# A change to a kernel

A Trainium2 kernel in raw Bass. Each change is traced through the code before it is run; then its result is given, and at the end why.

## The inputs

The reference program's inputs, by name, type and shape:

~~~text
x: float32 [4, 512, 256]
ctx_1024: float32 [4, 512, 256]
mask_Bx1xS2_ik0: int32 [4, 1, 512]
mask_BxSxS2_ik0: int32 [4, 512, 512]
L0_attn_Wq: float32 [256, 256]
L0_attn_bq: float32 [256]
L0_attn_Wk: float32 [256, 256]
L0_attn_bk: float32 [256]
L0_attn_Wv: float32 [256, 256]
L0_attn_bv: float32 [256]
L0_xattn_Wq: float32 [256, 256]
L0_xattn_bq: float32 [256]
L0_xattn_Wk: float32 [256, 256]
L0_xattn_bk: float32 [256]
L0_xattn_Wv: float32 [256, 256]
L0_xattn_bv: float32 [256]
L0_ffn_Wr: float32 [256, 8]
L0_ffn_br: float32 [8]
L0_ffn_W1: float32 [8, 256, 512]
L0_ffn_b1: float32 [8, 512]
L0_ffn_W2: float32 [8, 512, 256]
L0_ffn_b2: float32 [8, 256]
L1_attn_Wq: float32 [256, 256]
L1_attn_Wk: float32 [256, 256]
L1_attn_Wv: float32 [256, 256]
L1_attn_Wo: float32 [256, 256]
L1_xattn_Wq: float32 [256, 256]
L1_xattn_bq: float32 [256]
L1_xattn_Wk: float32 [256, 256]
L1_xattn_bk: float32 [256]
L1_xattn_Wv: float32 [256, 256]
L1_xattn_bv: float32 [256]
L1_xattn_Wo: float32 [256, 256]
L1_xattn_bo: float32 [256]
L1_ffn_Wqkv: float32 [6, 256, 3072]
L1_ffn_q_scale: float32 [6, 64]
L1_ffn_k_scale: float32 [6, 64]
L1_ffn_Wo: float32 [6, 1024, 256]
L1_ffn_ln_g: float32 [6, 256]
L1_ffn_ln_b: float32 [6, 256]
L1_ffn_W1: float32 [6, 256, 1364]
L1_ffn_b1: float32 [6, 1364]
L1_ffn_W2: float32 [6, 682, 256]
L1_ffn_b2: float32 [6, 256]
~~~

## The kernel

This version passes the check below. Parts that the changes do not touch are left out, as marked.

~~~python
from contextlib import ExitStack, contextmanager
import concourse.bass as bass
from concourse import mybir
P = 128
F32 = mybir.dt.float32
ALU = mybir.AluOpType
ACT = mybir.ActivationFunctionType
AX = mybir.AxisListType
PSUM_BANKS = 8
BANK = 512
LOWEST = -3.0e38
LN_EPS = 1e-5
MASKED = -1.0e30
class Psum:
    def __init__(self, shared, first=0, previous=None, single=False):
        self.first, self.previous, self.single = first, previous, single
        self.tensor, self.filled, self.drained = shared["psum"], shared["filled"], shared["drained"]
        self.earlier = shared["contents"]
        self.bank, self.number, self.per = {}, {}, [0] * PSUM_BANKS
    def fill(self, key, bank):
        assert key not in self.bank, key
        self.bank[key], self.number[key] = bank, self.per[bank] + 1
        self.per[bank] += 1
    def finish(self, shared, iterations):
        shared["contents"] = [n + iterations * m for n, m in zip(self.earlier, self.per)]
    def ap(self, key):
        return self.tensor[:, self.bank[key], :]
    def sem_filled(self, key):
        return self.filled[self.bank[key]]
    def sem_drained(self, key):
        return self.drained[self.bank[key]]
    def start(self, key, it):
        b = self.bank[key]
        return it * self.per[b] + (self.earlier[b] - self.first * self.per[b])
    def before(self, key, it):
        return self.start(key, it) + (self.number[key] - 1)
    def last_time(self, key, it):
        assert self.earlier[self.bank[key]] + self.number[key] > self.per[self.bank[key]]
        return self.start(key, it) + (self.number[key] - self.per[self.bank[key]])
    def count(self, key, it):
        return self.start(key, it) + self.number[key]
    def in_last_body(self, key, it):
        if key not in self.previous.bank:
            return None
        b = self.previous.bank[key]
        if self.single:
            return self.previous.count(key, it - 1)
        assert b == self.bank[key]
        assert self.per[b] - self.number[key] == self.previous.per[b] - self.previous.number[key]
        return self.count(key, it - 1)
class MlpStageWeights:
    PARTS = (0, 4, 2, 1, 3, 5)
    def __init__(self, nc, ctx, shared, w, tabs):
        L, D, QKV = w["Wqkv"].shape
        INNER, HID, TB, DH = QKV // 3, w["W2"].shape[1], 4, 64
        KC, OC, HC = D // P, INNER // P, -(-HID // P)
        HREM = HID - (HC - 1) * P
        def sb(name, shape):
            return ctx.enter_context(nc.sbuf_tensor("f_" + name, shape, F32, side="right"))
        def sem(name):
            return shared["sems"].enter_context(nc.semaphore("f_" + name))
# ... lines 62 to 79 left out
    def load_first(self, sp):
        sp.dma_start(self.rope[:], self.tabs["rope"]).then_inc(self.consts, 16)
        band, W = self.tabs["band"], P // 2
        sp.dma_start(self.band[0:W, :, 0:W], band[0:W, :, P:P + W]).then_inc(self.consts, 16)
        sp.dma_start(self.band[0:W, :, W:P], band[0:W, :, W:P]).then_inc(self.consts, 16)
        sp.dma_start(self.band[W:P], band[W:P, :, P:2 * P]).then_inc(self.consts, 16)
        self.load_scales(sp, 0)
        for i in self.PARTS:
            self.load_part(sp, 0, i)
        self.load_wo(sp, 0)
    def place_mlp(self, nc, ctx):
        _, KC, _ = self.wqkv.shape
        D = self.wo.shape[2]
        self.w1 = ctx.enter_context(nc.sbuf_tensor("f_w1", [P, KC, (2 * self.HC - 1) * P], F32))
        self.w2 = ctx.enter_context(nc.sbuf_tensor("f_w2", [P, self.HC, D], F32))
    def load_scales(self, sp, l):
        for i, name in enumerate(("q_scale", "q_swap", "k_scale", "k_swap")):
            sp.dma_start(self.qks[:, i, :], self.source[name][l].partition_broadcast(P)).then_inc(self.qks_landed, 16)
    def load_part(self, sp, l, i):
        cols = slice(i * self.HALF, (i + 1) * self.HALF)
        sp.dma_start(self.wqkv[:, :, cols], self.source["Wqkv"][l].rearrange("(c p) n -> p c n", p=P)[:, :, cols]
                     ).then_inc(self.qkv_landed[i], 16)
    def load_wo(self, sp, l):
        sp.dma_start(self.wo[:], self.source["Wo"][l].rearrange("(c p) n -> p c n", p=P)).then_inc(self.wo_landed, 16)
    def load_w1(self, sp, l):
        w = self.source
        source, full, W = w["W1"][l].rearrange("(c p) n -> p c n", p=P), (self.HC - 1) * P, P // 2
# ... lines 107 to 116 left out
    def load_w2(self, sp, l):
        w, full = self.source, (self.HC - 1) * P
        sp.dma_start(self.w2[:, 0:self.HC - 1, :],
                     w["W2"][l][0:full].rearrange("(c p) n -> p c n", p=P)).then_inc(self.w2_landed, 16)
        for row in (0, P // 2):
            sp.dma_start(self.w2[row:row + self.HREM, self.HC - 1, :], w["W2"][l][full:self.HID]
                         ).then_inc(self.w2_landed, 16)
            sp.dma_start(self.w2[row + self.HREM:row + self.HREM + 1, self.HC - 1, :],
                         w["b2"][l].partition_broadcast(1)).then_inc(self.w2_landed, 16)
def stage_l1_ffn(nc, shared, weights, before, out):
    ident, x_all = shared["ident"], shared["x"]
    w = weights.source
    L, D, QKV = w["Wqkv"].shape
    INNER = QKV // 3
    HID = w["W2"].shape[1]
    H, DH = 16, 64
    WINDOW = W = 64
    TB = 4
    NB = x_all.shape[1] // TB
    KC = D // P
    OC = INNER // P
    HC = -(-HID // P)
    HREM = HID - (HC - 1) * P
    HALF = INNER // 2
    G = H // 4
    QK_SCALE = 8.0
    PARTS = weights.PARTS
    with ExitStack() as ctx:
        def sb(name, shape):
            return ctx.enter_context(nc.sbuf_tensor("f_" + name, shape, F32))
        def sem(name):
            return shared["sems"].enter_context(nc.semaphore("f_" + name))
# ... lines 149 to 161 left out
        qT = sb("qT", [P, H // 2, P])
        kT = sb("kT", [P, H // 2, TB * P])
# ... lines 164 to 185 left out
        saved = sem("saved")
        tab_ready = sem("tab_ready")
        sq_ready = sem("sq_ready")
        rot_ready = sem("rot_ready")
        rope_done = sem("rope_done")
        ss_ready = sem("ss_ready")
        ssm_ready = sem("ssm_ready")
        rn_ready = sem("rn_ready")
        qk_ready = sem("qk_ready")
        nb_ready = sem("nb_ready")
        exp_ready = sem("exp_ready")
        rs_ready = sem("rs_ready")
        prob_ready = sem("prob_ready")
        part_weights, qks_weights, wo_weights = weights.qkv_landed, weights.qks_landed, weights.wo_landed
        w1_weights, w2_weights = weights.w1_landed, weights.w2_landed
        xs_ready = sem("xs_ready")
        stat_ready = sem("stat_ready")
        mv_ready = sem("mv_ready")
        eps_ready = sem("eps_ready")
# ... lines 205 to 217 left out
        N = G * TB
        NQ = 4 * TB
        ITS = L * NB
        ORDER = {0: 0, 2: 1, 1: 2, 3: 3}
        def heads(ap):
            return ap.rearrange("p (h d) -> p h d", d=DH)
        def body():
            def of(m):
                return -1 if m < 0 else 0
            for n in range(N):
                t, g = divmod(n, G)
                ahead, nxt = ((t + 2) % TB, int(t >= 2)), ((t + 1) % TB, int(t == TB - 1))
                def project(i):
                    return ("qkv", ahead[1], ahead[0], i)
                def rotate(i):
                    return ("rot", ahead[1], ahead[0], i)
                if n == N - 1:
                    yield ("f1b", -1)
                yield ("s", 0, n)
                yield ("pt", of(n - 2), n - 2)
                yield ("r", of(n - 1), n - 1)
                if g == 0:
                    yield from [("tr", 0, t, 1, n), project(0), ("tr", 0, t, 3, n), project(4)]
                elif g == 1:
                    yield from [("norm", nxt[1], nxt[0]), rotate(0), project(2)]
                    if n == 9:
                        yield ("xnt", -1, 0)
                    yield project(1)
                elif g == 2:
                    yield from [("tr", nxt[1], nxt[0], 0, n), rotate(2), rotate(1), project(3),
                                ("tr", nxt[1], nxt[0], 2, n)]
                else:
                    yield from [rotate(3), ("pow", ahead[1], ahead[0]), project(5)]
                yield from {
                    1: [("f2", -2, 0), ("f2", -2, 1)], 3: [("wo", -1, 3)],
                    4: [("tab", 1, 0)], 5: [("f2", -2, 2), ("f2", -2, 3)], 6: [("sum", -2)],
                    7: [("xt", 1, 0), ("wo", 0, 0), ("xt", 1, 1), ("ln", -1)], 8: [("end", -2), ("xn", -1)], 9: [("xnt", -1, 1)],
                    10: [("f1g", -1, 0), ("f1g", -1, 1)], 11: [("f1a", -1, 0), ("f1a", -1, 1), ("wo", 0, 1)],
                    12: [("tab", 1, 1), ("f1g", -1, 2), ("f1g", -1, 3)], 13: [("f1a", -1, 2), ("f1a", -1, 3)],
                    14: [("f1g", -1, 4), ("f1p", -1)],
                    15: [("f1a", -1, 4), ("wo", 0, 2)]}.get(n, ())
                yield ("e", 0, n)
                yield ("pv", of(n - 3), n - 3)
        full = list(body())
        banks, ring = {}, {"p": 0, "t": 0}
        for step in full:
            kind = step[0]
            if kind in ("xt", "xnt", "tr", "pt"):
                banks[step] = 2 + ring["t"] % 2
                ring["t"] += 1
            elif kind == "s":
                for i in range(2):
                    banks[step + (i,)] = 4 + i
            elif kind == "pv" and step[2] % 2 == 0:
                banks[("o",) + step[1:]] = 7
            elif kind in ("qkv", "wo", "f2", "f1g", "f1a", "f1p"):
                banks[step] = (0, 1, 6)[ring["p"] % 3]
                ring["p"] += 1
        def present(step, it):
            j = it + step[1]
            return 0 <= j < ITS and (step[0] not in ("sum", "end") or j >= ITS - NB)
        phases, ps = [], None
        for first, end in ((it, it + 1) for it in range(-1, ITS + 2)):
            ps = Psum(shared, first, ps, True)
            steps = [step for step in full if present(step, first)]
            for key, bank in banks.items():
# ... lines 284 to 287 left out
        def wait_filled(eng, ps, key, it):
            eng.wait_ge(ps.sem_filled(key), ps.count(key, it))
        def wait_drained(eng, ps, key, it):
            eng.wait_ge(ps.sem_drained(key), ps.count(key, it))
        def wait_drained_in_last_body(eng, ps, key, it):
            n = ps.in_last_body(key, it)
            if n is not None:
                eng.wait_ge(shared["drained"][ps.previous.bank[key]], n)
        def out_key(m):
            return ("o", -1 if m < 0 else 0, m - m % 2)
        def tile(it, t):
            return it % NB * TB + t
        def key_blocks(ap, t, half):
            blocks = ap.rearrange("p (k j) -> p k j", j=W)
            if half:
                return blocks[:, 2 * t:2 * t + 2, :]
            if t:
                return blocks[:, 2 * t - 1:2 * t + 1, :][:, ::-1, :]
            return blocks[:, 0:2 * TB:2 * TB - 1, :]
# ... lines 307 to 309 left out
        def _(sp):
            def announce(landed, each_load, l):
                sp.wait_ge(landed, (l * NB + 1) * each_load)
                sp.sem_inc(landed, (NB - 1) * each_load)
            def copy_near(ps, it, off, t):
                wait_drained(sp, ps, ("qkv", off, t, 5), it)
                sp.dma_start(v_near[0:W, t, :], v[0:W, t, :]).then_inc(near_ready[t], 16)
                if t + 1 < TB:
                    sp.dma_start(v_near[W:P, t + 1, :], v[W:P, t, :]).then_inc(near_ready[t + 1], 16)
            def shift(ps, it, b):
                at = (b - 1) % NB * TB
                wait_drained(sp, ps, ("wo", -1, TB - 1), it)
                sp.dma_start(xs[1:P, :, :], x_all[0:P - 1, at:at + TB, P:D]).then_inc(xs_ready, 16)
                sp.dma_start(xs[0:1, 1:TB, :], x_all[P - 1:P, at:at + TB - 1, P:D]).then_inc(xs_ready, 16)
            def load_old(n):
                if n:
                    sp.wait_ge(old_added, n)
                sp.dma_start(entering[:], before[:, n * TB:(n + 1) * TB, :]).then_inc(old_landed, 16)
            def one_body(ps, it, b, l, loads):
                def has(step):
                    return step[0] in [s[0] for s in full] and any(s == step for s in steps)
# ... lines 331 to 385 left out
        def _(pe):
            def transposes(key, it, parts):
                pe.wait_ge(ps.sem_drained(key), ps.before(key, it))
                for n, (slot, src) in enumerate(parts):
                    mm = nc.tensor.transpose(ps.ap(key)[:, slot * P:(slot + 1) * P], src, ident[:])
                mm.then_inc(ps.sem_filled(key), 1)
            pe.wait_ge(pads, 1)
            for steps, ps, it, _ in phases:
                for step in steps:
# ... lines 395 to 410 left out
                                                  start=c == 0, stop=c == KC - 1)
                        mm.then_inc(ps.sem_filled(step), 1)
                    elif kind == "tr":
                        t, i = step[2:4]
                        if i < 2:
                            pe.wait_ge(rope_done, (it + off) * NQ + 4 * t + ORDER[i] + 1)
                        else:
                            pe.wait_ge(qk_ready, (it + off) * 2 * TB + 2 * t + i - 1)
                        transposes(step, it, [(n, raw[:, (4 * t + i) % 8, n * P:(n + 1) * P]) for n in range(4)])
                    elif kind == "s":
                        t, g = divmod(step[2], G)
                        if g == 0:
                            for i in (0, 2):
                                if t:
                                    wait_drained(pe, ps, ("tr", 0, t, i, step[2] - 2), it)
                                else:
                                    wait_drained_in_last_body(pe, ps, ("tr", 1, t, i, N - 2), it)
                        if g == 2:
                            for i in (1, 3):
                                wait_drained(pe, ps, ("tr", 0, t, i, step[2] - 2), it)
                        for i in range(2):
                            key = step + (i,)
                            pe.wait_ge(ps.sem_drained(key), ps.before(key, it))
                        for n in range(2):
                            for half in range(2):
                                for i in range(2):
                                    key = step + (i,)
                                    rows = slice(i * DH, (i + 1) * DH)
                                    asks = slice(half * W, (half + 1) * W)
                                    mm = nc.tensor.matmul(ps.ap(key)[asks, n * P:(n + 1) * P],
                                                          qT[rows, 2 * g + n, asks],
                                                          key_blocks(kT[rows, 2 * g + n, :], t, half),
                                                          start=True, stop=True)
                                    if n == half == 1:
                                        mm.then_inc(ps.sem_filled(key), 1)
                    elif kind == "pt":
                        m = step[2]
                        pe.wait_ge(prob_ready, it * N + m + 1)
                        transposes(step, it, [(n, prob[:, (4 * m + n) % 16, :]) for n in range(4)])
                    elif kind == "pv":
                        m = step[2]
                        t, g = divmod(m % N, G)
                        if m % 2 == 0:
                            pe.wait_ge(ps.sem_drained(out_key(m)), ps.before(out_key(m), it))
                        if g == 0:
                            pe.wait_ge(near_ready[t], (it + off + 1) * (32 if t else 16))
                        if m >= -2:
                            wait_drained(pe, ps, ("pt", off, m), it)
                            out = ps.ap(out_key(m))
                        else:
                            wait_drained_in_last_body(pe, ps, ("pt", 0, m + N), it)
                            out = ps.previous.ap(out_key(m + N))
                        for i in range(2):
                            pair = 2 * g + i
                            for half in range(2):
                                for n in range(2):
                                    h = 2 * pair + n
                                    at = (2 * i + n) * P + half * W
                                    mm = nc.tensor.matmul(
                                        out[n * DH:(n + 1) * DH,
                                            pair % 4 * P + half * W:pair % 4 * P + (half + 1) * W],
                                        (v if half else v_near)[:, t, h * DH:(h + 1) * DH],
                                        pT[:, m % 2, at:at + W],
                                        start=True, stop=True, skip_group_check=True)
                        if m % 2 == 1:
                            mm.then_inc(shared["filled"][7], 1)
# ... lines 477 to 531 left out
        def evacuate_probs(eng, copy, ps, step, it):
            wait_filled(eng, ps, step, it)
            copy(pT[:, step[2] % 2, :], ps.ap(step)).then_inc(ps.sem_drained(step), 1)
        @block.scalar
        def _(act):
            act.wait_ge(pads, 1)
            for steps, ps, it, _ in phases:
                for step in steps:
# ... lines 540 to 553 left out
                    elif kind == "tr":
# ... lines 555 to 557 left out
                        n = 4 * (i % 2)
                        dst = qT[:, n:n + 4, :] if i < 2 else kT[:, n:n + 4, t * P:(t + 1) * P]
                        nc.scalar.copy(dst, src).then_inc(ps.sem_drained(step), 1)
                    elif kind == "e":
# ... lines 562 to 566 left out
                            ex = nc.scalar.activation(pr, pr, ACT.Exp, bias=nb[:, t % 2, h:h + 1],
                                                      scale=rq8[:, t, h:h + 1],
                                                      accum_out=sums[:, t % 2, h:h + 1])
                        ex.then_inc(exp_ready, 1)
                    elif kind == "pt" and step[2] % 2 == 0:
                        evacuate_probs(act, nc.scalar.copy, ps, step, it)
                    elif kind == "pv" and step[2] % 2 == 1:
                        m = step[2]
                        g = m % G
                        if m >= -2:
                            out, n = ps.ap(out_key(m)), ps.count(out_key(m), it)
                        else:
                            out, n = ps.previous.ap(out_key(m + N)), ps.in_last_body(out_key(m + N), it)
                        act.wait_ge(shared["filled"][7], n)
                        nc.scalar.copy(oT[:, 4 * (g // 2):4 * (g // 2) + 4, :],
                                       out.rearrange("p (n q) -> p n q", q=P)).then_inc(shared["drained"][7], 1)
                    elif kind == "xnt":
                        c = step[2]
                        if c == 0:
                            act.wait_ge(w1_weights, (it + off + 1) * 128)
                        wait_filled(act, ps, step, it)
                        nc.scalar.activation(xnT[:, c, :], ps.ap(step), ACT.Identity, bias=ln_b[:, c:c + 1],
# ... lines 589 to 599 left out
        def _(dve):
            def evac(out, in_):
                return nc.vector.tensor_copy(out, in_)
# ... lines 603 to 613 left out
            for steps, ps, it, _ in phases:
                for step in steps:
# ... lines 616 to 642 left out
                    elif kind == "norm":
# ... lines 644 to 646 left out
                        for i in range(2, 4):
                            dve.wait_ge(rope_done, (it + off) * NQ + 4 * t + ORDER[i] + 1)
                            k = heads(raw[:, (4 * t + i) % 8, :])
                            norm = rn[:, t % 2, 8 * i:8 * i + 8].unsqueeze(2).broadcast_to([P, 8, DH])
                            nc.vector.tensor_tensor(k, k, norm, ALU.mult).then_inc(qk_ready, 1)
                    elif kind == "s":
                        n = step[2]
                        t, g = divmod(n, G)
                        if n >= 2:
                            old = ("pt", -1 if n < 4 else 0, n - 4)
                            if old in ps.bank:
                                wait_filled(dve, ps, old, it)
                        else:
                            old = ("pt", 0, N + n - 4)
                            seen = ps.in_last_body(old, it)
                            if seen is not None:
                                dve.wait_ge(shared["filled"][ps.previous.bank[old]], seen)
                        for i in range(2):
                            key = step + (i,)
                            wait_filled(dve, ps, key, it)
                            for j in range(2):
                                h = 4 * g + 2 * j + i
                                red = nc.vector.tensor_tensor_reduce(
                                    prob[:, (4 * n + 2 * j + i) % 16, :],
                                    ps.ap(key)[:, j * P:(j + 1) * P],
                                    band[:, min(t, 1), :], 1.0, LOWEST, ALU.add, ALU.max,
                                    mx[:, t % 2, h:h + 1])
                            red.then_inc(ps.sem_drained(key), 1)
                        for i in range(2):
                            wait_drained(dve, ps, step + (i,), it)
                        nc.vector.scalar_tensor_tensor(
                            out=nb[:, t % 2, 4 * g:4 * g + 4], in0=mx[:, t % 2, 4 * g:4 * g + 4], scalar=-1.0,
                            in1=rq8[:, t, 4 * g:4 * g + 4], op0=ALU.mult, op1=ALU.mult).then_inc(nb_ready, 1)
                    elif kind == "pt" and step[2] % 2 == 1:
                        evacuate_probs(dve, evac, ps, step, it)
                    elif kind == "r":
                        m = step[2]
                        t, g = divmod(m % N, G)
                        dve.wait_ge(exp_ready, it * N + m + 1)
# ... lines 686 to 810 left out
def stage_wide(nc, shared, w_self, w_cross, rope, load_later):
    ident, x_all = shared["ident"], shared["x"]
    D = x_all.shape[2]
    TB = 4
    NB = x_all.shape[1] // TB
    S = TB * P
    KC = D // P
    BODIES = 2 * NB
    SCALE = (128.0 ** -0.5, float(D) ** -0.5)
    with ExitStack() as ctx:
        def sb(name, shape, dt=F32):
            return ctx.enter_context(nc.sbuf_tensor(f"w_{name}", shape, dt))
        def sem(name):
            return shared["sems"].enter_context(nc.semaphore(f"w_{name}"))
        xT = sb("xT", [P, KC, S])
        srcT = sb("srcT", [P, KC, S])
        qT = sb("qT", [P, 2, KC, S])
        kT = sb("kT", [P, 2, KC, S])
# ... lines 829 to 858 left out
        def body():
            early = {0: [("xt", 1, 0), ("xt", 1, 1)], 1: [("q", 1, 1)], 2: [("k", 1, 1)], 3: [("v", 1, 1)]}
            late = {0: [("q", 1, 0)], 1: [("k", 1, 0)], 2: [("v", 1, 0)], 3: []}
            for n in range(TB):
                off = -1 if n == 0 else 0
                yield from [("s", 0, n), ("max", 0, n), ("pt", off, n - 1), ("e", 0, n), *early[n],
                            ("pv", off, n - 1), *late[n]]
                if n == 1:
                    yield from [("ln", -1), ("bias", 1)]
                if n == 2:
                    yield ("norm", -1)
                if n == 3:
                    yield ("mask", 1)
        full = list(body())
        banks, ring = {}, 0
        for step in full:
# ... lines 875 to 884 left out
        def cross(j):
            return j >= NB
        def present(step, it):
            j = it + step[1]
            return 0 <= j < BODIES and (cross(j) or step[0] != "mask")
        phases, ps = [], None
        for it in range(-1, BODIES + 1):
# ... lines 892 to 898 left out
        def tile(j, t):
            return j % NB * TB + t
        def wait_filled(eng, ps, key, it):
            eng.wait_ge(ps.sem_filled(key), ps.count(key, it))
        def wait_drained(eng, ps, key, it):
            eng.wait_ge(ps.sem_drained(key), ps.count(key, it))
        def wait_filled_in_last_body(eng, ps, key, it):
            n = ps.in_last_body(key, it)
            if n is not None:
                eng.wait_ge(shared["filled"][banks[key]], n)
        def wait_drained_in_last_body(eng, ps, key, it):
            n = ps.in_last_body(key, it)
            if n is not None:
                eng.wait_ge(shared["drained"][banks[key]], n)
        def wait_filled_two_ago(eng, ps, kind, n, it):
            if n >= 1:
                key = (kind, -1 if n == 1 else 0, n - 2)
                if key in ps.bank:
                    wait_filled(eng, ps, key, it)
            else:
                wait_filled_in_last_body(eng, ps, (kind, 0, TB - 2), it)
        def wait_probs(eng, ps, it, n):
            if cross(it - (n < 0)):
                eng.wait_ge(exp_ready, (it - NB) * TB + n + 1)
            elif n < 0:
                wait_drained_in_last_body(eng, ps, ("s", 0, TB - 1), it)
            else:
                wait_drained(eng, ps, ("s", 0, n), it)
        block = ctx.enter_context(nc.Block())
        @block.sync
        def _(sp):
            def load_source(b):
                sp.dma_start(srcT[:], w_cross["ctxT"][b].rearrange("(c p) s -> p c s", p=P)).then_inc(src_ready, 16)
                sp.dma_start(mask_int[:], w_cross["mask"][b].partition_broadcast(P)).then_inc(mask_landed, 16)
            load_later(sp, load_source)
            for b in range(1, NB):
                _, ps, it = phases[NB + b - 1]
                wait_filled(sp, ps, ("v", 1, 1), it)
                sp.wait_ge(keep_ready, b)
                load_source(b)
        @block.tensor
        def _(pe):
            def empty(key, it):
                pe.wait_ge(ps.sem_drained(key), ps.before(key, it))
            for steps, ps, it in phases:
                for step in steps:
# ... lines 945 to 974 left out
                            mm = nc.tensor.matmul(ps.ap(step), w["W" + kind][:, c, e * P:(e + 1) * P],
                                                  (xT if kind == "q" else src)[:, c, :],
                                                  start=c == 0, stop=c == KC - 1)
# ... lines 978 to 1008 left out
                    elif kind == "pv":
                        n = step[2]
                        if n == 0:
                            for i in range(2):
                                wait_drained_in_last_body(pe, ps, ("v", 1, i), it)
                        wait_drained(pe, ps, ("pt", off, n), it)
                        empty(step, it)
                        for k in range(TB):
# ... lines 1017 to 1020 left out
        def _(act):
            for steps, ps, it in phases:
                for step in steps:
# ... lines 1024 to 1037 left out
                    elif kind == "e":
# ... lines 1039 to 1045 left out
                        else:
                            wait_filled_two_ago(act, ps, "pt", t, it)
                            nc.scalar.activation(prob[:, t % 2, :], ps.ap(("s", 0, t)), ACT.Exp, bias=bias,
                                                 scale=SCALE[0], accum_out=total
                                                 ).then_inc(ps.sem_drained(("s", 0, t)), 1)
                    elif kind == "pt":
                        n = step[2]
                        if n >= 0:
                            wait_filled_two_ago(act, ps, "pv", n, it)
                        else:
                            wait_filled_in_last_body(act, ps, ("pv", 0, TB - 3), it)
                        wait_filled(act, ps, step, it)
                        nc.scalar.copy(pT[:, n % 2, :], ps.ap(step)).then_inc(ps.sem_drained(step), 1)
        @block.vector
        def _(dve):
# ... lines 1061 to 1075 left out
            for steps, ps, it in phases:
                for step in steps:
# ... lines 1078 to 1106 left out
                    elif kind == "max":
# ... lines 1108 to 1110 left out
                        if cross(j):
                            wait_filled_two_ago(dve, ps, "pt", t, it)
                            wait_filled(dve, ps, key, it)
                            nc.vector.scalar_tensor_tensor(out=prob[:, t % 2, :], in0=ps.ap(key), scalar=SCALE[1],
# ... lines 1115 to 1117 left out
                            nc.vector.tensor_tensor_reduce(prob[:, t % 2, :], prob[:, t % 2, :], add_mask[:, t, :], 1.0,
                                                           LOWEST, ALU.add, ALU.max,
                                                           mx[:, at:at + 1]).then_inc(mx_ready, 1)
                        else:
                            wait_filled(dve, ps, key, it)
                            nc.vector.reduce_max(mx[:, at:at + 1], ps.ap(key), AX.X).then_inc(mx_ready, 1)
                        dve.wait_ge(mx_ready, j * TB + t + 1)
                        nc.vector.tensor_scalar(nb[:, at:at + 1], mx[:, at:at + 1], -1.0 if cross(j) else -SCALE[0],
                                                None, ALU.mult).then_inc(nb_ready, 1)
                    elif kind == "pv":
# ... lines 1128 to 1130 left out
                        wait_probs(dve, ps, it, n)
                        nc.vector.reciprocal(rs[:, at:at + 1], sums[:, at:at + 1]).then_inc(rs_ready, 1)
                        if t == 0:
                            dve.wait_ge(biased, j + 1)
# ... lines 1135 to 1139 left out
                    elif kind == "ln":
                        for t in range(TB):
                            if t == TB - 1:
                                wait_drained(dve, ps, ("pv", -1, -1), it)
                            else:
                                wait_drained_in_last_body(dve, ps, ("pv", 0, t), it)
                            ins = nc.vector.bn_stats(stat[:, t, :], x_all[:, tile(j, t), :])
                        ins.then_inc(stat_ready, 1)
# ... lines 1148 to 1179 left out
def stage_moe(nc, shared, w, rows, expert_rows):
    ident, x_all = shared["ident"], shared["x"]
    T, D = x_all.shape[1:]
    TB = 4
    NB = T // TB
    S = TB * P
    KC = D // P
    E = w["Wr"].shape[2]
    HID = w["W1"].shape[3]
    HC = HID // P
    TOP_K = 2
    J = T * TOP_K + E - 1
    JW = J + 1
    RING, YRING = 8, 4
    WHOLE = 12582912.0
    I32 = mybir.dt.int32
    with ExitStack() as ctx:
        def sb(name, shape, dt=F32):
            return ctx.enter_context(nc.sbuf_tensor(f"m_{name}", shape, dt))
        def sem(name):
            return shared["sems"].enter_context(nc.semaphore(f"m_{name}"))
# ... lines 1201 to 1210 left out
        earlier = sb("earlier", [P, P])
# ... lines 1212 to 1264 left out
        ps = Psum(shared, 0, None, True)
# ... lines 1266 to 1276 left out
        def wait_filled(eng, key):
            eng.wait_ge(ps.sem_filled(key), ps.count(key, 0))
        def wait_drained(eng, key):
            eng.wait_ge(ps.sem_drained(key), ps.count(key, 0))
        def wait_empty(eng, key):
            eng.wait_ge(ps.sem_drained(key), ps.before(key, 0))
        def wait_y_saved(eng, j):
            for i in range(YRING):
                eng.wait_ge(y_saved[i], 16 * len(range(i, j, YRING)))
        block = ctx.enter_context(nc.Block())
        @block.sync
        def _(sp):
            sp.dma_start(rows.rearrange("(t p) d -> p t d", p=P), x_all[:]).then_inc(rows_saved, 16)
            for j in range(J):
                sp.wait_ge(y_ready, j + 1)
                sp.dma_start(expert_rows[j * P:(j + 1) * P, :], y[:, j % YRING, :]).then_inc(y_saved[j % YRING], 16)
        @block.tensor
        def _(pe):
            def route(b):
                for c in range(KC):
                    wait_drained(pe, ("xt", b, c))
                if b == 0:
                    wait_empty(pe, "route")
                for t in range(TB):
                    at = (b * TB + t) * E
                    for c in range(KC):
                        mm = nc.tensor.matmul(ps.ap("route")[:, at:at + E], xT[:, b % 2, c, t * P:(t + 1) * P],
                                              w["Wr"][:, c, :], start=c == 0, stop=c == KC - 1)
                if b == NB - 1:
                    mm.then_inc(ps.sem_filled("route"), 1)
            def turn(j):
                key = ("tr", j)
                pe.wait_ge(landed[j % RING], (j // RING + 1) * 16)
                wait_empty(pe, key)
                for c in range(KC):
                    mm = nc.tensor.transpose(ps.ap(key)[:, c * P:(c + 1) * P], got[:, j % RING, c * P:(c + 1) * P], ident[:])
                mm.then_inc(ps.sem_filled(key), 1)
# ... lines 1314 to 1332 left out
            mm.then_inc(ps.sem_filled("before"), 1)
# ... lines 1334 to 1398 left out
        def _(dve):
            done = [0]
            def chained(ins):
                done[0] += 1
                ins.then_inc(routed, 1)
                dve.wait_ge(routed, done[0])
            def copy_W1(j):
                e = nc.vector.value_load(expert_int[0:1, j:j + 1], min_val=0, max_val=E - 1)
                nc.vector.tensor_copy(W1[:, j % 2], w["W1"][:, bass.ds(e, 1)].rearrange("p e c m -> p (e c) m")
                                      ).then_inc(W1_ready, 1)
# ... lines 1409 to 1438 left out
            chained(nc.vector.tensor_scalar(tiles_up[:], ps.ap("before")[:, T * E:(T + 1) * E], 1.0 / P,
                                            (P / 2 - 0.5) / P, ALU.mult, ALU.add))
            chained(nc.vector.tensor_scalar(tiles_up[:], tiles_up[:], WHOLE, None, ALU.add))
            chained(nc.vector.tensor_scalar(tiles[:], tiles_up[:], -WHOLE, None, ALU.add))
            chained(nc.vector.tensor_tensor(ahead[:], w["before"][:], tiles[:].unsqueeze(1).broadcast_to([P, E, E]),
                                            ALU.mult))
# ... lines 1445 to 1448 left out
                op0=ALU.mult, op1=ALU.add).then_inc(ps.sem_drained("before"), 1)
# ... lines 1450 to 1500 left out
            for b in range(NB):
                for t in range(TB):
                    x = x_all[:, b * TB + t, :]
                    for k in range(TOP_K):
                        at = J + n
                        dve.wait_ge(landed[at % RING], (at // RING + 1) * 16)
                        if k:
                            dve.wait_ge(summed, n)
# ... lines 1509 to 1528 left out
        def _(pool):
# ... lines 1530 to 1542 left out
            for b in range(NB):
                for t in range(TB):
                    for k in range(TOP_K):
# ... lines 1546 to 1549 left out
                        nc.gpsimd.indirect_dma_start(
                            got[:, at % RING, :], None, expert_rows,
                            bass.IndirectOffsetOnAxis(ap=slot_int[:, col:col + 1], axis=0)
                        ).then_inc(landed[at % RING], 16)
                        n += 1
                if b:
# ... lines 1556 to 1561 left out
def stage_heads(nc, shared, w_self, w_cross, preload):
    ident, x_all = shared["ident"], shared["x"]
    D = x_all.shape[2]
    TB = 4
    NB = x_all.shape[1] // TB
    S = TB * P
    KC = D // P
    H, DH, ROWS = 16, 16, 32
    HPC = P // ROWS
    QC = H // HPC
    N = TB * QC
    BODIES = 2 * NB
    scale = float(DH) ** -0.5
    with ExitStack() as ctx:
        def sb(name, shape, dt=F32):
            return ctx.enter_context(nc.sbuf_tensor(f"h_{name}", shape, dt))
        def sem(name):
            return shared["sems"].enter_context(nc.semaphore(f"h_{name}"))
        xT = sb("xT", [P, KC, S])
        srcT = sb("srcT", [P, KC, S])
        qT = sb("qT", [P, 2, QC, S])
        kT = sb("kT", [P, 2, QC, S])
# ... lines 1584 to 1613 left out
        def body():
            def of(m):
                return -1 if m < 0 else 0
            units = {1: ("q", 0), 2: ("k", 0), 5: ("q", 1), 6: ("k", 1), 9: ("q", 2), 10: ("k", 2), 13: ("q", 3),
                     14: ("k", 3)}
            for n in range(N):
                e, m = n - 1, n - 2
                first, second = [], []
                if n in units:
                    first.append((units[n][0], 1, units[n][1]))
                if n % 4 == 3:
                    t = (n - 7) // 4
                    first += [("den", of(t), t % TB), ("div", of(t), t % TB)]
                if n % 4 == 0:
                    t = (n - 8) // 4
                    first.append(("wo", of(t), t % TB))
                if n == 0:
                    first += [("xt", 1, 0), ("xt", 1, 1)]
                if n in (4, 12):
                    second.append(("v", 1, n // 8))
                yield ("s", 0, n)
                if n % 4 == 1:
                    t = (n - 5) // 4
                    yield ("rs", of(t), t % TB)
                yield from [("max", 0, n, 0), ("max", 0, n, 1), ("pt", of(m), m, 0), ("e", of(e), e, 0),
                            ("e", of(e), e, 1), ("pt", of(m), m, 1), *first, ("max", 0, n, 2), ("max", 0, n, 3),
                            ("pt", of(m), m, 2), ("e", of(e), e, 2), ("e", of(e), e, 3), ("pt", of(m), m, 3), *second]
                if n == 5:
                    yield ("ln", -1)
                if n == 6:
                    yield from [("norm", -1), ("bo", 1)]
                if n % 4 == 1:
                    yield ("mask", 0, TB - 1) if n == 1 else ("mask", 1, n // 4 - 1)
                yield ("pv", of(n - 3), n - 3)
        full = list(body())
        banks, ring = {}, 0
        for step in full:
# ... lines 1651 to 1661 left out
        def cross(j):
            return j >= NB
        def present(step, it):
            j = it + step[1]
            return 0 <= j < BODIES and (cross(j) or step[0] not in ("mask", "bo"))
        phases, ps = [], None
        for it in range(-1, BODIES + 1):
# ... lines 1669 to 1675 left out
        def keys(j, t):
            return S if cross(j) else (t + 1) * P
        def tile(j, t):
            return j % NB * TB + t
        def group(it, m):
            return it * N + m
        def wait_filled(eng, ps, key, it):
            eng.wait_ge(ps.sem_filled(key), ps.count(key, it))
        def wait_drained(eng, ps, key, it):
            eng.wait_ge(ps.sem_drained(key), ps.count(key, it))
        def wait_drained_in_last_body(eng, ps, key, it):
            n = ps.in_last_body(key, it)
            if n is not None:
                eng.wait_ge(shared["drained"][banks[key]], n)
        def out_key(m):
            return ("o", -1 if m < 0 else 0, m // QC % TB)
        block = ctx.enter_context(nc.Block())
# ... lines 1693 to 1695 left out
            def load_source(b):
                sp.dma_start(srcT[:], w_cross["ctxT"][b].rearrange("(c p) s -> p c s", p=P)).then_inc(src_ready, 16)
            def load_mask(n):
                b, t = divmod(n, TB)
                sp.dma_start(mask_int[:, n % 2, :], w_cross["mask"][b][t * P:(t + 1) * P, :]
                             ).then_inc(mask_landed[n % 2], 16)
# ... lines 1702 to 1715 left out
        def _(pe):
            def empty(key, it):
                pe.wait_ge(ps.sem_drained(key), ps.before(key, it))
            pe.wait_ge(pads, 1)
            pe.wait_ge(w_self["landed"], w_self["loads"])
            for steps, ps, it in phases:
                if it == NB - 1:
                    pe.wait_ge(w_cross["landed"], w_cross["loads"])
                for step in steps:
# ... lines 1725 to 1745 left out
                            mm = nc.tensor.matmul(ps.ap(step), w["W" + kind][:, c, e * P:(e + 1) * P],
                                                  (xT if kind == "q" else src)[:, c, :],
                                                  start=c == 0, stop=c == KC - 1)
# ... lines 1749 to 1782 left out
                    elif kind == "pv":
# ... lines 1784 to 1791 left out
                        for i in (2, 3):
                            if m >= -2:
                                wait_drained(pe, ps, ("pt", off, m, i), it)
                            else:
                                wait_drained_in_last_body(pe, ps, ("pt", 0, m + N, i), it)
                        out = ps.tensor[:, 1, :]
                        blocks = keys(j, t) // P
# ... lines 1799 to 1826 left out
        def copy_probs(eng, copy, ps, step, it):
            m, i = step[2:]
            width = keys(it + step[1], m // QC % TB)
            wait_filled(eng, ps, step, it)
            copy(pT[:, group(it, m) % 2 * HPC + i, 0:width], ps.ap(step)[:, 0:width]).then_inc(ps.sem_drained(step), 1)
# ... lines 1832 to 1878 left out
        def _(dve):
            nc.vector.memset(v[:, :, :, D:D + DH], 0.0).then_inc(pads, 1)
            dve.wait_ge(w_self["landed"], w_self["loads"])
            for steps, ps, it in phases:
# ... lines 1883 to 2001 left out
def mk_decoder(nc, ins, out):
    B, S, D = ins["x"].shape
    TILES = B * S // P
    rows = nc.dram_tensor("token_rows", [TILES * P, D], F32, kind="Internal").ap()
    expert_rows = nc.dram_tensor("expert_rows", [(2 * TILES + 7) * P, D], F32, kind="Internal").ap()
    scratch = nc.dram_tensor("x_before_mlp", [P, TILES, D], F32, kind="Internal").ap()
    with ExitStack() as ctx:
        def sb(c, name, shape, dt=F32):
            return c.enter_context(nc.sbuf_tensor(name, shape, dt))
        psum = ctx.enter_context(nc.psum_tensor("psum", [P, PSUM_BANKS, BANK], F32))
# ... lines 2012 to 2015 left out
        landed = {n: ctx.enter_context(nc.semaphore("landed_" + n)) for n in ("x", "x_rest", "a0", "x0", "moe", "a1", "x1")}
        shared["sems"] = ctx
        for n in ("filled", "drained"):
            shared[n] = [ctx.enter_context(nc.semaphore(f"bank{b}_{n}")) for b in range(PSUM_BANKS)]
        shared["contents"] = [8] * PSUM_BANKS
        made = ctx.enter_context(nc.semaphore("made"))
        with ExitStack() as attention:
            loads = []
            place = attention
            def weight(stage, name, shape, src):
                t = sb(place, f"w_{stage}_{name}", shape)
                loads.append((stage, t[:], src))
                return t
            def chunks(ap):
                return ap.rearrange("(c p) n -> p c n", p=P)
            ORDER = ("a0", "x0", "moe", "a1", "x1")
            a0, x0, moe, a1, x1 = {}, {}, {}, {}, {}
            KC = D // P
# ... lines 2034 to 2062 left out
            E, _, HID = ins["L0_ffn_W1"].shape
# ... lines 2064 to 2077 left out
            def load_later(sp, load_source):
                for st in ORDER:
                    for of, dst, src in loads:
                        if of == st:
                            sp.dma_start(dst, src).then_inc(landed[st], 16)
                    if st == "a0":
                        sp.dma_start(x_all[:, S // P:, :], x_tiles[:, S // P:, :]).then_inc(landed["x_rest"], 16)
                    elif st == "x0":
                        load_source(0)
            with nc.Block() as block:
                @block.sync
                def _(sp):
                    sp.dma_start(ident[:], ins["ident"]).then_inc(landed["x"], 16)
                    sp.dma_start(x_all[:, 0:S // P, :], x_tiles[:, 0:S // P, :]).then_inc(landed["x"], 16)
                @block.vector
                def _(dve):
                    for bank in range(PSUM_BANKS):
                        dve.sem_inc(shared["filled"][bank], 8)
                        dve.sem_inc(shared["drained"][bank], 8)
                    nc.vector.memset(half_pow[:], -0.5).then_inc(made, 1)
                    dve.wait_ge(made, 1)
# ... lines 2099 to 2106 left out
def tables():
    import numpy as np
    f32 = np.float32
    S, D, E, DH = 512, 256, 8, 64
# ... lines 2111 to 2121 left out
    half = np.arange(0, DH, 2, dtype=f32)
# ... lines 2123 to 2137 left out
def lay_out(inputs):
    import numpy as np
    a = {n: np.asarray(v) for n, v in inputs.items()}
    D = a["x"].shape[-1]
    g = {n: a[n] for n in ("x", "mask_Bx1xS2_ik0", "mask_BxSxS2_ik0")}
    g["ctxT"] = a["ctx_1024"].transpose(0, 2, 1)
    def columns(v, chunks):
        out = np.zeros(v.shape[:-1] + (chunks * P,), v.dtype)
        out[..., :v.shape[-1]] = v
        return out.reshape(v.shape[:-1] + (chunks, P)).swapaxes(-1, -2)
    def spaced(v):
        out = np.zeros(v.shape[:-1] + (D // 16, 32), v.dtype)
        out[..., :16] = v.reshape(v.shape[:-1] + (D // 16, 16))
        return out.reshape(v.shape[:-1] + (2 * D,))
# ... lines 2152 to 2181 left out
def kernel(**inputs):
# ... lines 2183 to 2189 left out
    ins = {n: nc.dram_tensor(f"in_{n}", v.shape, _mybir.dt.from_np(v.dtype), kind="ExternalInput").ap()
           for n, v in laid.items()}
    out = nc.dram_tensor("out", laid["x"].shape, F32, kind="ExternalOutput").ap()
# ... lines 2193 to 2196 left out
~~~

## The check

Each version is built for the chip and then run in the instruction-level simulator with its race detector on. The run must end, and the outputs must be finite and agree with the reference within bounds. A version can fail by a data race, a semaphore race, a deadlock, NaN or inf, wrong values, a read of memory that it has not written, or a refusal by the build. The simulator fills memory that was never written with NaN and refuses most reads of bytes that still belong to an earlier tile.

## Change 1, to the kernel above

~~~diff
--- before.py
+++ after.py
@@ -192,6 +192,7 @@
         ssm_ready = sem("ssm_ready")
         rn_ready = sem("rn_ready")
         qk_ready = sem("qk_ready")
+        even_max = sem("even_max")
         nb_ready = sem("nb_ready")
         exp_ready = sem("exp_ready")
         rs_ready = sem("rs_ready")
@@ -257,7 +258,8 @@
                     14: [("f1g", -1, 4), ("f1p", -1)],
                     15: [("f1a", -1, 4), ("wo", 0, 2)]}.get(n, ())
                 yield ("e", 0, n)
-                yield ("pv", of(n - 3), n - 3)
+                if n % 2:
+                    yield from [("pv", of(n - 3), n - 3), ("pv", of(n - 2), n - 2)]
         full = list(body())
         banks, ring = {}, {"p": 0, "t": 0}
         for step in full:
@@ -265,7 +267,7 @@
             if kind in ("xt", "xnt", "tr", "pt"):
                 banks[step] = 2 + ring["t"] % 2
                 ring["t"] += 1
-            elif kind == "s":
+            elif kind == "s" and step[2] % 2 == 0:
                 for i in range(2):
                     banks[step + (i,)] = 4 + i
             elif kind == "pv" and step[2] % 2 == 0:
@@ -417,7 +419,7 @@
                         else:
                             pe.wait_ge(qk_ready, (it + off) * 2 * TB + 2 * t + i - 1)
                         transposes(step, it, [(n, raw[:, (4 * t + i) % 8, n * P:(n + 1) * P]) for n in range(4)])
-                    elif kind == "s":
+                    elif kind == "s" and step[2] % 2 == 0:
                         t, g = divmod(step[2], G)
                         if g == 0:
                             for i in (0, 2):
@@ -431,18 +433,20 @@
                         for i in range(2):
                             key = step + (i,)
                             pe.wait_ge(ps.sem_drained(key), ps.before(key, it))
-                        for n in range(2):
-                            for half in range(2):
-                                for i in range(2):
-                                    key = step + (i,)
-                                    rows = slice(i * DH, (i + 1) * DH)
-                                    asks = slice(half * W, (half + 1) * W)
-                                    mm = nc.tensor.matmul(ps.ap(key)[asks, n * P:(n + 1) * P],
-                                                          qT[rows, 2 * g + n, asks],
-                                                          key_blocks(kT[rows, 2 * g + n, :], t, half),
-                                                          start=True, stop=True)
-                                    if n == half == 1:
-                                        mm.then_inc(ps.sem_filled(key), 1)
+                        for m in (0, 1):
+                            for n in range(2):
+                                for half in range(2):
+                                    for i in range(2):
+                                        key = step + (i,)
+                                        rows = slice(i * DH, (i + 1) * DH)
+                                        asks = slice(half * W, (half + 1) * W)
+                                        at = (2 * m + n) * P
+                                        mm = nc.tensor.matmul(ps.ap(key)[asks, at:at + P],
+                                                              qT[rows, 2 * (g + m) + n, asks],
+                                                              key_blocks(kT[rows, 2 * (g + m) + n, :], t, half),
+                                                              start=True, stop=True)
+                                        if m == n == half == 1:
+                                            mm.then_inc(ps.sem_filled(key), 1)
                     elif kind == "pt":
                         m = step[2]
                         pe.wait_ge(prob_ready, it * N + m + 1)
@@ -454,12 +458,8 @@
                             pe.wait_ge(ps.sem_drained(out_key(m)), ps.before(out_key(m), it))
                         if g == 0:
                             pe.wait_ge(near_ready[t], (it + off + 1) * (32 if t else 16))
-                        if m >= -2:
-                            wait_drained(pe, ps, ("pt", off, m), it)
-                            out = ps.ap(out_key(m))
-                        else:
-                            wait_drained_in_last_body(pe, ps, ("pt", 0, m + N), it)
-                            out = ps.previous.ap(out_key(m + N))
+                        wait_drained(pe, ps, ("pt", off, m), it)
+                        out = ps.ap(out_key(m))
                         for i in range(2):
                             pair = 2 * g + i
                             for half in range(2):
@@ -573,10 +573,7 @@
                     elif kind == "pv" and step[2] % 2 == 1:
                         m = step[2]
                         g = m % G
-                        if m >= -2:
-                            out, n = ps.ap(out_key(m)), ps.count(out_key(m), it)
-                        else:
-                            out, n = ps.previous.ap(out_key(m + N)), ps.in_last_body(out_key(m + N), it)
+                        out, n = ps.ap(out_key(m)), ps.count(out_key(m), it)
                         act.wait_ge(shared["filled"][7], n)
                         nc.scalar.copy(oT[:, 4 * (g // 2):4 * (g // 2) + 4, :],
                                        out.rearrange("p (n q) -> p n q", q=P)).then_inc(shared["drained"][7], 1)
@@ -661,19 +658,25 @@
                             seen = ps.in_last_body(old, it)
                             if seen is not None:
                                 dve.wait_ge(shared["filled"][ps.previous.bank[old]], seen)
+                        both = ("s", 0, n - n % 2)
                         for i in range(2):
-                            key = step + (i,)
+                            key = both + (i,)
                             wait_filled(dve, ps, key, it)
                             for j in range(2):
                                 h = 4 * g + 2 * j + i
                                 red = nc.vector.tensor_tensor_reduce(
                                     prob[:, (4 * n + 2 * j + i) % 16, :],
-                                    ps.ap(key)[:, j * P:(j + 1) * P],
+                                    ps.ap(key)[:, (n % 2 * 2 + j) * P:(n % 2 * 2 + j + 1) * P],
                                     band[:, min(t, 1), :], 1.0, LOWEST, ALU.add, ALU.max,
                                     mx[:, t % 2, h:h + 1])
-                            red.then_inc(ps.sem_drained(key), 1)
-                        for i in range(2):
-                            wait_drained(dve, ps, step + (i,), it)
+                            if n % 2:
+                                red.then_inc(ps.sem_drained(key), 1)
+                        if n % 2:
+                            for i in range(2):
+                                wait_drained(dve, ps, both + (i,), it)
+                        else:
+                            red.then_inc(even_max, 1)
+                            dve.wait_ge(even_max, it * (N // 2) + n // 2 + 1)
                         nc.vector.scalar_tensor_tensor(
                             out=nb[:, t % 2, 4 * g:4 * g + 4], in0=mx[:, t % 2, 4 * g:4 * g + 4], scalar=-1.0,
                             in1=rq8[:, t, 4 * g:4 * g + 4], op0=ALU.mult, op1=ALU.mult).then_inc(nb_ready, 1)
~~~

### Trace

1. The hunks, in order.
- Hunk 1 adds the semaphore `even_max`.
- Hunk 2 emits `pv` only at odd `n`, as `n - 3` and `n - 2`; this touches `pT`, `oT`, `v`, `v_near` and bank 7.
- Hunk 3 gives banks 4 and 5 a key only for even `s` steps.
- Hunk 4 runs the PE `s` branch only at even steps.
- Hunk 5 doubles the score matmuls: columns `(2 * m + n) * P`, slots `2 * (g + m) + n` of `qT` and `kT`.
- Hunk 6 drops the previous-body branch of PE `pv`, with its `wait_drained_in_last_body`.
- Hunk 7 drops the same branch on ACT.
- Hunk 8 makes DVE read the pair's key, signal `drained` at odd `n` only, and use `even_max` at even `n`.

2. Score operands. `G = 4`, `N = 16`, so even steps have `g` 0 or 2. At `g = 0` the slots are 0, 1, 2, 3; at `g = 2` they are 4, 5, 6, 7, inside `H // 2 = 8`. `at` takes 0, 128, 256, 384, and `at + P` ends at 512 = `BANK`. Are the added slots written before PE reads them? ACT writes `qT[:, n:n + 4, :]` with `n = 4 * (i % 2)`: `i` 0 and 2 fill slots 0 to 3 of `qT` and `kT`, `i` 1 and 3 fill slots 4 to 7. PE waits `for i in (0, 2)` at `g == 0` and `for i in (1, 3)` at `g == 2`. Those two waits cover exactly the four slots that each even step now reads.

3. Overwrite of `qT` and `kT`. Slots 0 to 3 are rewritten from the `tr` steps at `g == 2`, slots 4 to 7 from those at the next `g == 0`; both follow the reading `s` step on PE. The Trainium skill, "PSUM — Partial Sum Buffer", states that matmuls start and complete in program order, so a `tr` fill signal implies that the earlier score matmuls have ended. The reads moved one step earlier, away from the overwrite. ACT's wait in `tr` is left out.

4. Written-bits and row tiles. Every score matmul has `start=True, stop=True` and writes its own columns and partition half once. A later start clears bits of the bank, not data, and nothing accumulates, so all four column blocks survive. `i = 0` (rows 0 to 63) goes to bank 4 and `i = 1` (rows 64 to 127) to bank 5, so the two row tiles never share a bank.

5. Counts on banks 4 and 5. Each body has 8 keys per bank. `filled` rises once per even step at `m == n == half == 1`, the last matmul of each bank. `drained` rises once per bank at odd `n`. With base c: at `n = 0` PE waits `drained >= c` and raises `filled` to c+1; DVE at `n = 0` and `n = 1` waits `filled >= c+1`; at `n = 1` `drained` becomes c+1; PE at `n = 2` waits for c+1. At `n = 14` and 15 the values reach c+8. Can PE overwrite columns that the even step still reads? `dve.wait_ge(even_max, ...)` completes those reads before the odd step's reduces are issued, and only these raise `drained`. The filter that fills `ps.bank` (lines 284 to 287) is left out.

6. DVE indices. At `n = 1`, `g = 1`: columns `(2 + j) * P`, written by PE with `m = 1`, `n = j`, slot `2 * (0 + 1) + j`, rows `i`; the head is `h = 4 + 2j + i`, which is slot `2 + j`, half `i`. At `n = 15`, `g = 3`: `both` is step 14, slot `2 * (2 + 1) + j`, `h = 12 + 2j + i`. The heads match.

7. `even_max`. `s` has offset 0, so it runs for `it` 0 to `ITS - 1`. The target `it * 8 + n // 2 + 1` is 1 at the first step, 8 at `it = 0, n = 14`, 9 at `it = 1, n = 0`. DVE alone increments it and waits at once, so one increment meets each wait. `red` is the last of four reduces on a strict FIFO queue, and the `mx` read by `scalar_tensor_tensor` comes after its completion. The total number of semaphores cannot be formed from the printed lines.

8. Range of `pv`. `n = 1` gives `m` -2, -1; `n = 3` gives 0, 1; `n = 15` gives 12, 13. `m = -3` no longer occurs, so the removed branches were reachable only by a step that is gone. The key `("pt", off, m)` exists in the same body: `pt` runs -2 to 13 with the same `of`. The `o` keys stay -2, 0, ..., 12, and `filled[7]` and `drained[7]` each rise 8 times, now all within the body.

9. `pT` slots. `pT[:, m % 2]` is written after `wait_filled` on `pt m`, issued at `n = m + 2`. The last reader of that slot is `pv m - 2`. For even `m` it sits at `n = m + 1`, for odd `m` at `n = m`; both precede `pt m` on PE, so the fill signal orders the overwrite. For the read, `pv m` has `wait_drained(pe, ps, ("pt", off, m), it)`, raised by the copy itself.

10. `oT`. ACT's copy for odd `m` now comes at `n = m + 2`. Does it overwrite `oT[:, 0:4]` before `wo` of the previous tile has read it? `pv 5` is at the end of `n = 7`, after `("wo", 0, 0)`; `pv 9` follows `("wo", 0, 1)` at 11; `pv 13` follows `("wo", 0, 2)` at 15; `pv 1` follows `("wo", -1, 3)` at 3. The `pv` yield stands below the table of steps, and `act.wait_ge(shared["filled"][7], n)` is met by a matmul behind `wo`. The second half (`pv 3`, 7, 11, -1) lands at `n` 5, 9, 13, 1, two steps before its `wo`. The `wo` branch is left out.

11. `v` and `v_near`. The `near_ready` wait at `g == 0` belongs to even `m`, still at `n = m + 3`, and precedes the odd partner, which reads the same tile `t`.

12. Cycles. DVE `s 1` needs PE `s 0` and an old `pt` fill. PE `pv n - 2` needs DVE's copy of `pt n - 2`, which needs only PE's `pt` earlier in step `n`. PE `pv n - 3` needs `drained[7]` from ACT's copy at `n - 2`. PE `s n + 1` needs DVE `s n`. Each of these waits points to an earlier place in `full`.

13. Weighing. No printed line yields a fault. The riskiest new access is ACT's earlier write to `oT`, closed by the `pv` yield standing after the `wo` entries together with the wait on `filled[7]`; next is the longer life of banks 4 and 5, closed by `drained` at odd `n`. What remains lies in unprinted branches that might name odd `s` keys. The version should pass.

Verdict before the run: it passes the check (chance of passing: 85 in 100).

### Result

The version passed the check. It also gave the right result on a Trainium2 chip.

## Why change 1 passed

A near version failed with a data race:

~~~text
PsumBankConflict: PSUM bank conflict (core 0): DVE READ(psum) and the earlier PE WRITE(psum) both use PSUM bank 4, partitions 0-31, and nothing orders them: the earlier instruction is PE instruction #5576 and engine DVE is only synchronized with PE instructions through #5570.
Prior Instruction I-19052 :  PE Matmult out=[dt.float32@psum_set+2432:[[4096, 64], [1, 128]]] in=[dt.float32@f_kT_set+1536:[[4096, 64], [448, 2], [1, 64]], dt.float32@f_qT_set+384:[[1024, 64], [1, 64]]] start_tensor_calc=True stop_tensor_calc=True tile_size=(64, 64) tile_position=(0, 0) 
[cut]
~~~

From that version to this one (the hunks that bear on the fault; 2 others are left out):

~~~diff
--- before.py
+++ after.py
@@ -267,5 +268,5 @@
                 banks[step] = 2 + ring["t"] % 2
                 ring["t"] += 1
-            elif kind == "s":
+            elif kind == "s" and step[2] % 2 == 0:
                 for i in range(2):
                     banks[step + (i,)] = 4 + i
@@ -437,5 +438,5 @@
                                 for half in range(2):
                                     for i in range(2):
-                                        key = ("s", 0, step[2] + m, i)
+                                        key = step + (i,)
                                         rows = slice(i * DH, (i + 1) * DH)
                                         asks = slice(half * W, (half + 1) * W)
@@ -445,5 +446,5 @@
                                                               key_blocks(kT[rows, 2 * (g + m) + n, :], t, half),
                                                               start=True, stop=True)
-                                        if n == half == 1:
+                                        if m == n == half == 1:
                                             mm.then_inc(ps.sem_filled(key), 1)
                     elif kind == "pt":
@@ -658,6 +659,7 @@
                             if seen is not None:
                                 dve.wait_ge(shared["filled"][ps.previous.bank[old]], seen)
+                        both = ("s", 0, n - n % 2)
                         for i in range(2):
-                            key = step + (i,)
+                            key = both + (i,)
                             wait_filled(dve, ps, key, it)
                             for j in range(2):
~~~

The weak place is banks 4 and 5. An even `s` step now puts two head groups into one bank, `m = 0` in columns 0 to 255 and `m = 1` in 256 to 511. The Trainium skill, "PSUM — Partial Sum Buffer", states that two engines on one bank and quadrant collide even at disjoint columns, so DVE must wait for the bank's last matmul. `if m == n == half == 1` signals only there, and DVE waits on `key = both + (i,)`.

The near version kept a key per step and signalled at `n == half == 1`, which was a bank's last matmul in the original kernel but now falls mid-step. The message's write starts at 2432 = 4 × 512 + 384, so `at` is 384 and `m = n = 1`; `f_qT_set+384` is slot 3, and `tile_position=(0, 0)` gives `i = 0`, `half = 0`. That is matmul 12 of the step, counted from 0. The early signal for bank 4 sat on matmul 6, and 12 − 6 matches #5576 − #5570. The reader is cut from the message; it is likely the `tensor_tensor_reduce` of step 0. This version was right on the chip; no run of the near version on the chip is shown.

The trace in hindsight. Step 5 decided it: `filled` rises at `m == n == half == 1`, "the last matmul of each bank". It gave this as a count and never asked whether DVE could read a bank that PE was still writing; step 13 ranked `oT` first and did not name that line. Steps 3, 5 and 10 rested on left-out lines (ACT's `tr` wait, the `ps.bank` filter, the `wo` branch). Step 7 took the completion of four reduces from queue order. The result settles the doubts about the semaphore total and about unprinted uses of odd `s` keys.

To carry over. When a change packs a second group of matmuls into free columns of a PSUM bank, check that the increment which releases the reading engine sits on the last matmul into that bank, not on the last of the first group; disjoint columns do not separate two engines within a bank and quadrant.
